# Four graph layers, the first a dense attention with adjacency bias

A Trainium2 kernel in Tile, and a series of changes to it. Each change is traced through the code, then its result is given.

The attention walks 7 chunks of up to 476 queries, 32 groups of four heads and 13 pairs of key tiles, in slots numbered by `i`. For each pair VectorE copies two adjacency tiles, less a bound on the scores, into two PSUM banks; TensorE adds the scores of one head after another, using negated queries to take the previous head away. ScalarE exponentiates each stage into the `e0` to `e3` tiles, and TensorE multiplies these with `VA` into `po`. The sync queue brings in the next group's keys, queries and values and the next chunk's adjacency, while later squares of the adjacency are transposed in between. Issue order per engine follows the code, `touch` chains accesses to one bank, and tracked dependencies order the rest.

## The inputs

The reference program's inputs, by name, type and shape:

~~~text
x: float32 [3327, 128]
adj: float32 [3327, 3327]
L0_gnn_Wq: float32 [1024, 128]
L0_gnn_Wk: float32 [1024, 128]
L0_gnn_Wv: float32 [1024, 128]
L0_gnn_Wo: float32 [128, 1024]
L1_gnn_embed: float32 [128, 128]
L1_gnn_layer: float32 [256, 128]
L1_gnn_embed_bias: float32 [128]
L1_gnn_layer_bias: float32 [128]
L2_gnn_weight: float32 [128, 128]
L2_gnn_bias: float32 [128]
L3_gnn_W_in: float32 [128, 128]
L3_gnn_W_out: float32 [128, 128]
~~~

## The kernel

This version passes the check below. Parts that the changes do not touch are left out, as marked.

~~~python
from collections import deque
from contextlib import ExitStack
import concourse.bass as bass
import concourse.tile as tile
from concourse import mybir
from concourse._compat import with_exitstack
from concourse.bass import ds
from concourse.masks import make_identity
F32 = mybir.dt.float32
F32R = mybir.dt.float32r
I32 = mybir.dt.int32
AF = mybir.ActivationFunctionType
ALU = mybir.AluOpType
AX = mybir.AxisListType
PSUM = bass.MemoryType.PSUM
DRAM = bass.MemoryType.DRAM
P = 128
N = 3327
D = 128
H = 8
HD = D * H
NT = 26
NP = NT * P
NQ = NT // 2
KW = NP // 4
HEADS = D
GN = HEADS * N
GP = GN + 4 * P
NC = 7
CW = 476
AW = 19 * NT
NG = HEADS // 4
HALF_SCALE = 0.5 * D ** -0.5
BOUND_MAX = 10.0
NOTHING = -1.0e30
LN_EPS = 1e-5
L1_EPS = 1e-7
L1_MAX_TANH = 1.0 - 1e-6
L2_MIN_NORM = 1e-15
L2_MAX_TANH = 1.0 - 1e-7
L2_MAXNORM = 1.0 - 0.004
def rows_of(t):
    return P - 1 if t == NT - 1 else P
def tiles_of(b):
    return range(4 * b, min(4 * b + 4, NT))
def pieces(m):
    return [(0, 112), (112, m)] if m == P - 1 else [(0, m)]
def width_of(c):
    return min(CW, N + 1 - c * CW)
def squares_of(c):
    return 0 if c < 0 else -(-min(CW * (c + 1), NP) // P)
@with_exitstack
def gnn_kernel(ctx: ExitStack, tc: tile.TileContext, x, adj, Wq, Wk, Wv, Wo, embed, layer,
               embed_bias, layer_bias, weight, bias, W_in, W_out, out):
    nc = tc.nc
    dram = ctx.enter_context(tc.tile_pool(name="dram", bufs=1, space=DRAM))
    const = ctx.enter_context(tc.tile_pool(name="const", bufs=1))
    ident = const.tile([P, P], F32, name="ident")
    make_identity(nc, ident)
    adjT = dram.tile([NP, NP], F32, name="adjT")
    by_tile = adjT.rearrange("(p t) n -> t p n", t=NT)
    v_d = dram.tile([NP, HD], F32, name="v_d")
    n2_d = {s: dram.tile([GP], F32, name=f"n2{s}_d") for s in "qk"}
    kraw_d = dram.tile([H, GP], F32, name="kraw_d")
    qS_d = dram.tile([2, H, GP], F32, name="qS_d")
    kS_d = dram.tile([2, H, HEADS, NP], F32, name="kS_d")
    oT_d = dram.tile([H + 1, GP], F32, name="oT_d")
    rowmax_d = dram.tile([4, NP], F32, name="rowmax_d")
    bound_d = dram.tile([NP], F32, name="bound_d")
    shift_d = dram.tile([HEADS, NP], F32, name="shift_d")
    bmax = const.tile([P, NT], F32, name="bmax")
    def load_x(pool):
        xs = pool.tile([P, NT, D], F32, name="xs")
        nc.vector.memset(xs[96:P, NT - 1, :], 0.0)
        for p0, p1 in pieces(P - 1):
            nc.sync.dma_start(xs[p0:p1], x[p0 * NT:p1 * NT].rearrange("(p t) d -> p t d", t=NT))
        nc.sync.dma_start(xs[P - 1:P, 0:NT - 1, :],
                          x[(P - 1) * NT:N].rearrange("(p t) d -> p t d", p=1))
        return xs
    copies = [0]
    def evac(o, i, scale=None):
        copies[0] += 1
        if copies[0] % 2:
            if scale is None:
                nc.scalar.copy(o, i)
            else:
                nc.scalar.activation(o, i, AF.Copy, scale=scale)
        elif scale is None:
            nc.vector.tensor_copy(o, i)
        else:
            nc.vector.tensor_scalar(o, i, scale, None, op0=ALU.mult)
    def over_d(s):
        return s.unsqueeze(2).to_broadcast([P, NT, D])
    def over_t(v):
        return v.unsqueeze(1).to_broadcast([P, NT, D])
    class Small:
        def __init__(self, pool, pre):
            self.pool, self.pre, self.n = pool, pre, 0
        def new(self):
            self.n += 1
            return self.pool.tile([P, NT], F32, name=f"{self.pre}{self.n}")
        def tt(self, a, b, op):
            o = self.new()
            nc.vector.tensor_tensor(o, a, b, op=op)
            return o
        def mul(self, a, b):
            return self.tt(a, b, ALU.mult)
        def add(self, a, b):
            return self.tt(a, b, ALU.add)
        def ts(self, a, s1, op0, s2=None, op1=None):
            o = self.new()
            if op1 is None:
                nc.vector.tensor_scalar(o, a, s1, None, op0=op0)
            else:
                nc.vector.tensor_scalar(o, a, s1, s2, op0=op0, op1=op1)
            return o
        def recip(self, a):
            o = self.new()
            nc.vector.reciprocal(o, a)
            return o
        def div(self, a, b):
            return self.mul(a, self.recip(b))
        def act(self, a, f, scale=1.0):
            o = self.new()
            nc.scalar.activation(o, a, f, scale=scale)
            return o
        def fused(self, a, s, op0, b, op1):
            o = self.new()
            nc.vector.scalar_tensor_tensor(o, a, s, b, op0=op0, op1=op1)
            return o
        def sqrt(self, a):
            v = self.ts(a, 1e-30, ALU.max)
            s = self.act(v, AF.Sqrt, 0.25)
            return self.fused(self.div(v, s), 0.25, ALU.mult, s, ALU.add)
        def artanh(self, a, top):
            v = self.ts(a, top, ALU.min)
            v2 = self.mul(v, v)
            r = self.fused(v, 1.0, ALU.add, self.recip(self.ts(v, -1.0, ALU.mult, 1.0, ALU.add)), ALU.mult)
            g = self.act(r, AF.Ln)
            s = self.ts(v2, 1.0 / 13.0, ALU.mult)
            for k in (11.0, 9.0, 7.0, 5.0, 3.0):
                s = self.fused(s, 1.0 / k, ALU.add, v2, ALU.mult)
            s = self.fused(s, 1.0, ALU.add, v, ALU.mult)
            small = self.ts(v, 0.25, ALU.is_lt)
            d = self.fused(g, -0.5, ALU.mult, s, ALU.add)
            return self.fused(g, 0.5, ALU.mult, self.mul(small, d), ALU.add)
    def sumsq(sm, a, tmp):
        nc.scalar.activation(tmp, a, AF.Square)
        o = sm.new()
        nc.vector.tensor_reduce(o, tmp, axis=AX.X, op=ALU.add)
        return o
    def normed(sm, xs, h, tmp):
        s = sm.new()
        nc.vector.tensor_reduce(s, xs, axis=AX.X, op=ALU.add)
        mean = sm.ts(s, 1.0 / D, ALU.mult)
        nc.vector.tensor_tensor(h, xs, over_d(mean), op=ALU.subtract)
        var = sm.ts(sumsq(sm, h, tmp), 1.0 / D, ALU.mult, LN_EPS, ALU.add)
        r = sm.recip(sm.sqrt(var))
        nc.vector.tensor_tensor(h, h, over_d(r), op=ALU.mult)
        nc.vector.tensor_scalar(h, h, 0.0, None, op0=ALU.max)
    def transposed(psum, src, dst):
        for c in range(7):
            ps = psum.tile([P, 4, P], F32, name="ps_t")
            ts = tiles_of(c)
            for t in ts:
                nc.tensor.transpose(ps[:, t - 4 * c, :], src[:, t, :], ident)
            evac(dst[:, ts[0] * P:(ts[-1] + 1) * P],
                 ps[:, :len(ts), :].rearrange("p a b -> p (a b)"))
    def weight_T(pool, psum, w, name, order=None, scale=None):
        k = w.shape[0] // P
        raw = pool.tile([P, k, P], F32, name="w_raw", bufs=2)
        nc.sync.dma_start(raw, w.rearrange("(k p) d -> p k d", p=P))
        wt = pool.tile([P, k * P], F32, name=name)
        for k0 in range(0, k, 4):
            m = min(4, k - k0)
            ps = psum.tile([P, 4, P], F32, name="ps_t")
# ... lines 177 to 185 left out
        return wt
    def places(tensor, t0, nt, n_el, offset=0):
        return bass.AP(tensor=tensor.tensor, offset=tensor.offset + offset + t0 * P,
                       ap=[[NT * P, P], [GP, n_el], [1, nt * P]])
    class Square:
        def __init__(self, pool, s, small=None):
            self.pool, self.s = pool, s
            self.small = small or pool
            self.rm = self.small.tile([P, 4], F32, name=f"rm{s % 4}")
        def load(self, j):
            if j == 0:
                self.cols = self.pool.tile([P, NT, P], F32, name="cols")
            self.rows = self.pool.tile([P, KW], F32, name="rows")
            n0 = self.s * P + 32 * j
            m = min(32, N - n0)
            if m < 32:
                nc.gpsimd.memset(self.rows, 0.0)
            for i in range(4):
                w = KW - (i == 3)
                nc.sync.dma_start(self.rows[32 * i:32 * i + m, :w], adj[n0:n0 + m, i * KW:i * KW + w])
            nc.gpsimd.memset(self.rows[96:P, KW - 1:KW], NOTHING)
        def turn(self, j, half):
            t0 = half * NQ
            nc.vector.transpose(self.cols[:, t0:t0 + NQ, 32 * j:32 * j + 32],
                                self.rows.rearrange("p (x t) -> p t x", t=NT)[:, t0:t0 + NQ, :])
        def largest(self, j):
            nc.vector.tensor_reduce(self.rm[:, j:j + 1], self.rows, axis=AX.X, op=ALU.max)
        def store(self):
            nc.sync.dma_start(by_tile[:, :, self.s * P:(self.s + 1) * P].rearrange("t p n -> p t n"), self.cols)
        def gather(self):
            for i in range(4):
                nc.sync.dma_start(rowmax_d[i, self.s * P:(self.s + 1) * P].rearrange("(j x) -> x j", x=32),
                                  self.rm[32 * i:32 * i + 32, :])
        def back(self):
            self.four = self.small.tile([P, 4], F32, name=f"four{self.s % 4}")
            nc.sync.dma_start(self.four, rowmax_d[:, self.s * P:(self.s + 1) * P].rearrange("i p -> p i"))
        def finish(self):
            b = self.small.tile([P, 1], F32, name=f"b{self.s % 4}")
            nc.vector.tensor_reduce(b, self.four, axis=AX.X, op=ALU.max)
            nc.vector.tensor_tensor(b, b, bmax[:, self.s:self.s + 1], op=ALU.add)
            nc.sync.dma_start(bound_d[self.s * P:(self.s + 1) * P].unsqueeze(1), b)
    def square(pool, s, small):
        q = Square(pool, s, small)
        for j in range(4):
            q.load(j)
            q.turn(j, 0)
            q.turn(j, 1)
            q.largest(j)
        q.store()
        return q
    def head_rows(tensor):
        return bass.AP(tensor=tensor.tensor, offset=tensor.offset, ap=[[N, HEADS], [1, N]])
    with tc.tile_pool(name="a1", bufs=1) as a1, tc.tile_pool(name="a2", bufs=2) as a2, \
            tc.tile_pool(name="a4", bufs=4) as a4, tc.tile_pool(name="a_t", bufs=1) as a_t, \
            tc.tile_pool(name="a_ps", bufs=6, space=PSUM) as a_ps, \
            tc.tile_pool(name="c_ps", bufs=1, space=PSUM) as c_ps:
# ... lines 242 to 244 left out
        h = a1.tile([P, NT, D], F32, name="h")
        tmp = a1.tile([P, NT, D], F32, name="tmp")
        hT = a1.tile([P, NP], F32, name="hT")
        normed(Small(a1, "s"), xs, h, tmp)
        transposed(a_ps, h, hT)
        ends = a1.tile([H + 1, P], F32, name="ends")
# ... lines 251 to 253 left out
        def projected(s, t, b):
            ps = a_ps.tile([P, 4 * P], F32, name="ps_t")
            nc.tensor.matmul(ps, hT[:, t * P:(t + 1) * P], w_t[s][:, b * 512:(b + 1) * 512], start=True, stop=True)
            return ps
        bounds = []
        for t0 in range(0, NT, 2):
            for s in "kq":
                st = {i: a2.tile([P, H, 2 * P], F32R if s == "q" else F32, name=f"st_{s}{i}")
                      for i in range(2 if s == "q" else 1)}
                n2 = a2.tile([P, 2, P], F32, name=f"n2{s}")
                for i in range(2):
                    t = t0 + i
                    sq = a4.tile([P, H, P], F32, name="sq")
# ... lines 267 to 281 left out
                for half in range(2) if s == "q" else ():
                    nc.sync.dma_start(places(qS_d, t0, 2, H, half * H * GP), st[half].bitcast(F32))
                nc.gpsimd.dma_start(bass.AP(tensor=n2_d[s].tensor, offset=n2_d[s].offset + t0 * P,
                                            ap=[[NT * P, P], [1, 2 * P]]), n2.rearrange("p t i -> p (t i)"))
            if t0 % 6 == 0 and len(bounds) < squares_of(0):
                bounds.append(square(a_t, len(bounds), a1))
                bounds[-1].gather()
        def bound_scores():
            kn = tmp.rearrange("p t d -> p (t d)")
            nc.sync.dma_start(kn[:, :N], head_rows(n2_d["k"]))
            km2 = a1.tile([P, 1], F32, name="km2")
            nc.vector.tensor_reduce(km2, kn[:, :N], axis=AX.X, op=ALU.max)
            qn = h.rearrange("p t d -> p (t d)")
            nc.gpsimd.memset(qn[:, N:NP], 0.0)
            nc.sync.dma_start(qn[:, :N], head_rows(n2_d["q"]))
            nc.vector.tensor_scalar(qn, qn, km2[:, 0:1], 1e-30, op0=ALU.mult, op1=ALU.max)
            b2 = a1.tile([P, NT], F32, name="b2")
            for b in range(7):
                ts = tiles_of(b)
                ps = a_ps.tile([P, 4, P], F32, name="ps_t")
                for t in ts:
                    nc.tensor.transpose(ps[:, t - 4 * b, :], qn[:, t * P:(t + 1) * P], ident)
                nc.vector.tensor_reduce(b2[:, ts[0]:ts[-1] + 1], ps[:, :len(ts), :], axis=AX.X, op=ALU.max)
            nc.scalar.activation(bmax, b2, AF.Sqrt)
            for b in bounds:
                b.back()
                b.finish()
            fm = a1.tile([P, 1], F32, name="fm")
            nc.vector.tensor_reduce(fm, bmax, axis=AX.X, op=ALU.max)
            ps = c_ps.tile([P, P], F32, name="ps_k")
            nc.tensor.transpose(ps[:1, :], fm, ident)
            fm1 = a1.tile([1, 1], F32, name="fm1")
            nc.vector.tensor_reduce(fm1, ps[:1, :], axis=AX.X, op=ALU.max)
            wide = const.tile([1, 1], I32, name="wide")
            nc.vector.tensor_scalar(wide, fm1, BOUND_MAX, None, op0=ALU.is_gt)
            return wide
        def k_halves(e):
            raw = a2.tile([P, NP], F32, name="st_q0")
            nc.gpsimd.memset(raw[:, N:NP], 0.0)
            nc.sync.dma_start(raw[:, :N], head_rows(kraw_d[e]))
            of = raw.rearrange("d (p q r) -> d r q p", q=NQ, r=2)
            for r in range(2):
                hi = a2.tile([P, NQ, P], F32R, name="st_k0")
                lo = a2.tile([P, NQ, P], F32R, name="st_q1")
                nc.scalar.copy(hi, of[:, r])
                nc.vector.tensor_tensor(lo, of[:, r], hi.bitcast(F32), op=ALU.subtract)
                for i, half in enumerate((hi, lo)):
                    nc.sync.dma_start(kS_d[i, e, :, r * NQ * P:(r + 1) * NQ * P],
                                      half.bitcast(F32).rearrange("d q p -> d (q p)"))
        v_rows = v_d.rearrange("(p t) d -> p t d", t=NT)
        for t0 in range(0, NT, 2):
# ... lines 333 to 336 left out
            sv = a2.tile([P, 2, HD], F32, name="st_v")
# ... lines 338 to 342 left out
    with tc.tile_pool(name="d1", bufs=1) as d1, tc.tile_pool(name="d2", bufs=2) as d2, \
            tc.tile_pool(name="d_ps", bufs=2, space=PSUM) as d_ps:
        loose = nc.values_load(wide[0:1, 0:1], min_val=0, max_val=1)
        def whole(src, w, name):
            o = d2.tile([H, 2, w], F32, name=name)
            nc.sync.dma_start(o, src.rearrange("i e n -> e i n"))
            nc.vector.tensor_tensor(o[:, 0], o[:, 0], o[:, 1], op=ALU.add)
            return o[:, 0]
        def k_of(d):
            return whole(kS_d[:, :, ds(d, 1), :].rearrange("i e a n -> i e (a n)"), NP, "kh")
        def q_of(d, c0, w, name):
            return whole(qS_d[:, :, 0:GN].rearrange("i e (d n) -> i e d n", n=N)[
                :, :, ds(d, 1), c0:c0 + w].rearrange("i e a n -> i e (a n)"), w, name)
        with tc.If(loose > 0):
            for s in range(squares_of(0), NT):
                square(d2, s, d2)
            for t in range(NT):
                m = rows_of(t)
                ar = d1.tile([P, NP], F32, name="ar")
# ... lines 362 to 364 left out
                with tc.For_i(0, HEADS, 1) as d:
                    kh = k_of(d).rearrange("e (r q p) -> e r q p", r=2, q=NQ)
                    qh = q_of(d, t * P, m, "qh")
                    mx = d2.tile([P, 8], F32, name="mx")
                    for r in range(2):
                        for b in range(4):
                            nq = min(4, NQ - 4 * b)
                            ps = d_ps.tile([P, 4, P], F32, name="ps_x")
# ... lines 373 to 375 left out
                            sc = d2.tile([P, 4, P], F32, name="sc")
# ... lines 377 to 380 left out
                    m1 = d2.tile([P, 1], F32, name="m1")
# ... lines 382 to 384 left out
            for c in range(NC):
                c0 = c * CW
                w = min(CW, N - c0)
                ac = d1.tile([P, NT, CW], F32, name="ac")
                for t in range(NT):
                    nc.sync.dma_start(ac[:, t, :w], by_tile[t, :, c0:c0 + w])
                with tc.For_i(0, HEADS, 1) as d:
                    kh = k_of(d).rearrange("e (r q p) -> e r q p", r=2, q=NQ)
                    qh = q_of(d, c0, w, "qc")
                    mb = d2.tile([P, CW], F32, name="mb")
                    nc.sync.dma_start(mb[:, :w], shift_d[ds(d, 1), c0:c0 + w].to_broadcast([P, w]))
                    vh = d2.tile([P, NT, H], F32, name="vh")
                    nc.sync.dma_start(vh.rearrange("p t e -> p (t e)"), bass.AP(
                        tensor=v_d.tensor, offset=v_d.offset,
                        ap=[[N * H, HEADS], [NT * H, P], [1, NT * H]])[ds(d, 1)].rearrange("a p x -> (a p) x"))
                    va = d2.tile([P, NT, H + 1], F32, name="va")
                    nc.vector.memset(va, 1.0)
                    nc.vector.tensor_copy(va[:, :, 0:H], vh)
                    po = d_ps.tile([P, CW], F32, name="po_x")
                    for t in range(NT):
                        m = rows_of(t)
                        s = d_ps.tile([P, 4 * P], F32, name="ps_y")
                        nc.tensor.matmul(s[:m, :w], kh[:, t % 2, t // 2, :m], qh, start=True, stop=True)
                        ex = d2.tile([P, CW], F32, name="ex")
                        nc.vector.tensor_tensor(ex[:m, :w], s[:m, :w], ac[:m, t, :w], op=ALU.add)
                        nc.vector.tensor_tensor(ex[:m, :w], ex[:m, :w], mb[:m, :w], op=ALU.subtract)
                        nc.scalar.activation(ex[:m, :w], ex[:m, :w], AF.Exp, scale=2.0)
                        nc.tensor.matmul(po[:H + 1, :w], va[:m, t, :], ex[:m, :w],
                                         start=(t == 0), stop=(t == NT - 1))
                    oh = d2.tile([H + 1, CW], F32, name="oh")
                    nc.vector.tensor_copy(oh[:, :w], po[:H + 1, :w])
                    nc.sync.dma_start(oT_heads[:, ds(d, 1), c0:c0 + w].rearrange("e a n -> e (a n)"), oh[:, :w])
    with tc.tile_pool(name="e1", bufs=1) as e1, tc.tile_pool(name="e_adj", bufs=30) as e_adj, \
            tc.tile_pool(name="e2", bufs=2) as e2, tc.tile_pool(name="e_e", bufs=1) as e_e, \
            tc.tile_pool(name="e_t", bufs=1) as e_t, \
            tc.tile_pool(name="e_ps", bufs=1, space=PSUM) as e_ps:
        KT = [e1.tile([P, 3, NQ * P], F32R, name=f"KT{i}") for i in range(2)]
        QS = [e1.tile([P, 4, CW], F32R, name=f"QS{i}") for i in range(2)]
        VA = [e1.tile([P, NT, 4, H + 1], F32, name=f"VA{i}") for i in range(2)]
        seen = e1.tile([P, 3], F32, name="seen")
        S = e_ps.tile([P, 7, 512], F32, name="S")
        po = e_ps.tile([P, 512], F32, name="po")
        def load_qk(c, g):
            b = (c * NG + g) % 2
            w, c0 = width_of(c), c * CW
            for j in range(4):
                d = 4 * g + j
                k0, nk = max(0, j - 1), 1 if j in (0, 3) else 2
                q_d = qS_d[:, :, d * N + c0:d * N + c0 + w].rearrange("i e n -> (i e) n")
                for r in range(2):
                    r0 = 64 * r + 32 * (1 - j % 2)
                    k_d = kS_d[:, :, d, r * NQ * P:(r + 1) * NQ * P].rearrange("i e n -> (i e) n")
                    for i in range(2):
                        nc.sync.dma_start(KT[b][r0 + 16 * i:r0 + 16 * i + 16, k0:k0 + nk, :].bitcast(F32),
                                          k_d.unsqueeze(1).to_broadcast([16, nk, NQ * P]))
                    nc.sync.dma_start(QS[b][r0:r0 + 16, j, :w].bitcast(F32), q_d)
                    for i in range(2):
                        nc.sync.dma_start(QS[b][r0 + 16 + 8 * i:r0 + 24 + 8 * i, j, :w].bitcast(F32),
                                          q_d[8 - 8 * i:16 - 8 * i])
        def negate_q(c, g):
            b, w = (c * NG + g) % 2, width_of(c)
            for j in range(3):
                for r in range(2):
                    r0 = 64 * r + 32 * (1 - j % 2)
                    nc.gpsimd.tensor_scalar(QS[b][r0:r0 + 32, j + 1, :w], QS[b][r0:r0 + 32, j, :w].bitcast(F32),
                                            -1.0, 0.0, op0=ALU.mult, op1=ALU.add)
        def load_v(c, g):
            v = e2.tile([P, 4, NT * H], F32, name="VR", bufs=1)
            nc.sync.dma_start(v, bass.AP(tensor=v_d.tensor, offset=v_d.offset + 4 * g * N * H,
                                         ap=[[NT * H, P], [N * H, 4], [1, NT * H]]))
            return v
        def spread_v(c, g, v):
            nc.gpsimd.tensor_copy(VA[(c * NG + g) % 2][:, :, :, 0:H], v.rearrange("p j (t e) -> p t j e", e=H))
        def all_here(c, g):
            return nc.gpsimd.tensor_copy(seen, KT[(c * NG + g) % 2][:, :, 0].bitcast(F32))
        def load_adj(c, t, shift):
            a = e_adj.tile([P, CW], F32, name="a")
            w = width_of(c)
            nc.sync.dma_start(a[:, :w], by_tile[t, :, c * CW:c * CW + w])
            nc.gpsimd.tensor_tensor(a[:, :w], a[:, :w], shift[:, :w], op=ALU.subtract)
            return a
        def load_shift(c):
            s = e2.tile([P, CW], F32, name="shb", bufs=1)
            nc.sync.dma_start(s[:, :width_of(c)], bound_d[c * CW:c * CW + width_of(c)].unsqueeze(0)
                              .to_broadcast([P, width_of(c)]))
            return s
        with tc.If(loose < 1), tc.manual_schedule():
            for i in range(2):
                nc.gpsimd.memset(VA[i], 1.0)
            zero = e2.tile([P, CW], F32, name="OS", bufs=1)[:32]
            nc.vector.memset(zero, 0.0)
            for i in range(2):
                nc.vector.memset(QS[i][:, 0, :].bitcast(F32), 0.0)
            for bank in [S[:, i, :] for i in range(7)] + [po]:
                nc.tensor.matmul(bank[:, :CW], zero[:, :P], zero, start=True, stop=True)
            pairs = [(c, g, q) for c in range(NC) for g in range(NG) for q in range(NQ)]
            n = len(pairs)
            adj_of, shift_of, v_of, e_of, here = {}, {}, {}, {}, {}
            def banks(u):
                odd = (4 - 2 * u) % 7
                return (odd + 1) % 7, odd
            touched = deque(maxlen=48)
            last = {}
            after = mybir.DependencyInfo(mybir.DependencyClass.Sync, mybir.DependencyReason.DATA)
            def touch(u, rows, x):
                of = {banks(u)[r] for r in rows}
                for y, other in touched:
                    if not of & other and x.ins.engine != y.ins.engine:
                        tc.declare_no_dep(x.ins, y.ins, reason="other banks")
                for i in of:
                    if i in last:
                        tc.add_manual_dep(x.ins, last[i].ins.name, after, reason="the same bank")
                    last[i] = x
                touched.append((x, of))
            def bank(u, r):
                return S[:, banks(u)[r], :width_of(pairs[u][0])]
            def seed(u, r):
                c, g, q = pairs[u]
                w = width_of(c)
                touch(u, [r], nc.vector.tensor_copy(bank(u, r), adj_of[c][2 * q + r][:, :w]))
            def scores(u, j):
                c, g, q = pairs[u]
                w, b = width_of(c), (c * NG + g) % 2
                for r in range(2):
                    x = nc.tensor.matmul(
                        bank(u, r), KT[b][64 * r:64 * r + 64, max(0, j - 1), q * P:(q + 1) * P],
                        QS[b][64 * r:64 * r + 64, j, :w], start=False, stop=True, skip_group_check=True)
                    if (j, q, r) == (0, 0, 0):
                        tc.add_manual_dep(x.ins, here.pop(c * NG + g).ins.name, after, reason="the loads")
                    touch(u, [r], x)
            def exps(u, j):
                w, (even, odd) = width_of(pairs[u][0]), banks(u)
                e = e_of[u, j] = e_e.tile([P, 2, CW], F32, name=f"e{j}", bufs=(5, 4, 3, 2)[j])
                if even > odd:
                    touch(u, (0, 1), nc.scalar.activation(e[:, :, :w], S[:, odd:even + 1, :w], AF.Exp, scale=2.0))
                    return
                for r in range(2):
                    touch(u, [r], nc.scalar.activation(e[:, 1 - r, :w], bank(u, r), AF.Exp, scale=2.0))
            def values(u, r):
                c, g, q = pairs[u]
                w, k = width_of(c), c * NG + g
                for j in range(4):
                    nc.tensor.matmul(po[32 * j:32 * j + H + 1, :w], VA[k % 2][:, 2 * q + r, j, :],
                                     e_of[u, j][:, 1 - r, :w], start=(q == 0 and r == 0),
                                     stop=(q == NQ - 1 and r == 1))
                if r == 0:
                    return
                for j in range(4):
                    del e_of[u, j]
            def store(u):
                c, g, q = pairs[u]
                w = width_of(c)
                o = e2.tile([P, CW], F32, name="OS", bufs=1)
                nc.vector.tensor_copy(o[:, :w], po[:, :w])
                w = min(w, N - c * CW)
                for j in range(4):
                    d = 4 * g + j
                    nc.gpsimd.dma_start(oT_d[:, d * N + c * CW:d * N + c * CW + w], o[32 * j:32 * j + H + 1, :w])
            def loads(u):
                c, g, q = pairs[u]
                k = c * NG + g
                if k + 1 < NC * NG:
                    nxt = divmod(k + 1, NG)
                    if q == 1:
                        load_qk(*nxt)
                        v_of[k + 1] = load_v(*nxt)
                    if q == 4:
                        negate_q(*nxt)
                        spread_v(*nxt, v_of.pop(k + 1))
                        here[k + 1] = all_here(*nxt)
                if c + 1 < NC and (g, q) == (0, 0):
                    plan_squares(c)
                if g == NG - 1 and c + 1 < NC:
                    if q == 0:
                        shift_of[c + 1] = load_shift(c + 1)
                        adj_of[c + 1] = []
                    while len(adj_of[c + 1]) < min(NT, 2 * q + 6):
                        adj_of[c + 1].append(load_adj(c + 1, len(adj_of[c + 1]), shift_of[c + 1]))
            behind = {}
            def plan(u, f, *a):
                behind.setdefault(u, []).append((f, a))
            def plan_squares(c):
                for k, s in enumerate(range(squares_of(c), squares_of(c + 1))):
                    sq, u = Square(e_t, s), (c * NG + 7 * k + 1) * NQ
                    for j in range(4):
                        plan(u, sq.load, j)
                        plan(u + 6, sq.turn, j, 0)
                        plan(u + 7, sq.turn, j, 1)
                        plan(u + 8, sq.largest, j)
                        u += NQ
                    plan(u - 4, sq.store)
                    plan(u - 4, sq.gather)
                    plan(u + 2, sq.back)
                    plan(u + NQ, sq.finish)
            v0 = load_v(0, 0)
            load_qk(0, 0)
            shift_of[0] = load_shift(0)
            negate_q(0, 0)
            spread_v(0, 0, v0)
            here[0] = all_here(0, 0)
            adj_of[0] = [load_adj(0, t, shift_of[0]) for t in range(NT)]
            def in_slot(i):
                j = -i % 4
                return (i - 3 * j) // 4, j
            for i in range(-4, 4 * n + 15):
                u, j = in_slot(i)
                if 0 <= u < n:
                    exps(u, j)
                at = i % 4
                if i == -4:
                    seed(0, 0)
                if at == 1:
                    for u, r in (((i + 3) // 4, 1), ((i + 7) // 4, 0)):
                        if u < n:
                            seed(u, r)
                u = (i - 14) // 4
                if at == 2 and 0 <= u < n and pairs[u][2] == NQ - 1:
                    store(u)
                if at == 3 and i > 0:
                    for f, a in behind.pop(i // 4, ()):
                        f(*a)
                if at % 2:
                    for k in (1, 2):
                        u, j = in_slot(i + k)
                        if 0 <= u < n:
                            scores(u, j)
                    u, r = ((i - 11) // 4, 0) if at == 3 else ((i - 13) // 4, 1)
                    if 0 <= u < n:
                        values(u, r)
                if at == 0 and 0 <= i // 4 < n:
                    loads(i // 4)
    xs = load_x(const)
    wts = ctx.enter_context(tc.tile_pool(name="wts", bufs=1))
    ones = wts.tile([P, 1], F32, name="ones")
    nc.vector.memset(ones, 1.0)
    def on_all(v, name):
        o = wts.tile([P, D], F32, name=name)
        nc.sync.dma_start(o, v.unsqueeze(0).to_broadcast([P, D]))
        return o
    def with_product(w, b):
        tmp = wts.tile([P, D], F32, name="w_tmp")
        nc.vector.tensor_tensor(tmp, w[:, 0:D], b, op=ALU.mult)
        nc.vector.tensor_reduce(w[:, D:D + 1], tmp, axis=AX.X, op=ALU.add)
        return w
    def row_sum(name, v):
        o, tmp = wts.tile([P, 1], F32, name=name), wts.tile([P, D], F32, name="w_tmp")
        nc.vector.tensor_tensor(tmp, v, v, op=ALU.mult)
        nc.vector.tensor_reduce(o, tmp, axis=AX.X, op=ALU.add)
        return o
    def clip_of(sm, n):
        return sm.ts(sm.recip(n), L2_MAXNORM, ALU.mult, 1.0, ALU.min)
    eb, lb, hb = on_all(embed_bias, "eb"), on_all(layer_bias, "lb"), on_all(bias, "hb")
    eb2, lb2, b2 = row_sum("eb2", eb), row_sum("lb2", lb), row_sum("b2", hb)
    with tc.tile_pool(name="w0", bufs=1) as w0:
# ... lines 639 to 646 left out
    emb_w = wts.tile([P, D + 1], F32, name="emb_w")
    nc.sync.dma_start(emb_w[:, 0:D], embed)
    lay_w = [wts.tile([P, D + 1], F32, name=f"lay_w{i}") for i in range(2)]
# ... lines 650 to 653 left out
    w_in = wts.tile([P, D], F32, name="w_in")
    nc.sync.dma_start(w_in, W_in)
    w_out = wts.tile([P, D], F32, name="w_out")
    nc.sync.dma_start(w_out, W_out)
    w2T = wts.tile([P, D + 1], F32, name="w2T")
    degT = wts.tile([P, NT], F32, name="degT")
    nc.vector.memset(degT, 1.0)
    with tc.tile_pool(name="f1", bufs=1) as f1, tc.tile_pool(name="f2", bufs=4) as f2, \
            tc.tile_pool(name="f_ps", bufs=3, space=PSUM) as f_ps:
        w_raw = f1.tile([P, D], F32, name="w_raw")
        nc.sync.dma_start(w_raw, weight)
        ps = f_ps.tile([P, 4, P], F32, name="ps_t")
# ... lines 666 to 668 left out
        wo = f1.tile([P, HD], F32, name="wo")
        nc.sync.dma_start(wo, Wo)
        wo_e = wo.rearrange("o (i e) -> o e i", e=H)
        woT = f1.tile([P, H, P], F32, name="woT")
        for k0 in (0, 4):
            ps = f_ps.tile([P, 4, P], F32, name="ps_t")
# ... lines 675 to 677 left out
        for t0 in range(0, NT, 2):
            ot = f2.tile([P, H + 1, 2 * P], F32, name="ot")
            (nc.sync if t0 % 4 else nc.gpsimd).dma_start(ot, places(oT_d, t0, 2, H + 1))
            rc = f2.tile([P, 2 * P], F32, name="rc")
# ... lines 682 to 684 left out
            for i in range(2):
                oT = f2.tile([P, H, P], F32, name="oT")
                for k0 in (0, 4):
                    ps = f_ps.tile([P, 4, P], F32, name="ps_t")
# ... lines 689 to 691 left out
                py = f_ps.tile([P, D], F32, name="ps_y")
# ... lines 693 to 695 left out
    big = ctx.enter_context(tc.tile_pool(name="big", bufs=1))
    strips = ctx.enter_context(tc.tile_pool(name="strips", bufs=4))
    part = ctx.enter_context(tc.tile_pool(name="part", bufs=3))
    banks_u = ctx.enter_context(tc.tile_pool(name="banks_u", bufs=1, space=PSUM))
    def bank_u(i):
        return banks_u.tile([P, 4 * P], F32, name=f"pu{i}")
    turn = [0]
    def next_bank():
        turn[0] += 1
        return bank_u(turn[0] % 7)
    def arr(name, w=D):
        return big.tile([P, NT, w], F32, name=name)
    def matT(name):
        return big.tile([P, NP], F32, name=name)
    def layer_norm(sm, xs, h):
        mv = sm.pool.tile([P, NT, 2], F32, name="mv")
        for t in range(NT):
            st = part.tile([P, 6], F32, name="st", bufs=8)
            nc.vector.bn_stats(st, xs[:, t, :])
            nc.vector.bn_aggr(mv[:, t, :], st)
        r = sm.recip(sm.sqrt(sm.ts(mv[:, :, 1], LN_EPS, ALU.add)))
        off = sm.mul(sm.ts(mv[:, :, 0], -1.0, ALU.mult), r)
        for t in range(NT):
            nc.scalar.activation(h[:, t, :], xs[:, t, :], AF.Relu, scale=r[:, t:t + 1], bias=off[:, t:t + 1])
    def columns_of(c):
        ts = tiles_of(c)
        return slice(ts[0] * P, (ts[-1] + 1) * P)
    def column_squares(sm, of, dst_of=None):
        o = sm.new()
        ps = bank_u(7)
        for c in range(7):
            ts = tiles_of(c)
            src = of(c)
            sq = part.tile([P, 4 * P], F32, name="sq")
# ... lines 730 to 737 left out
    def transposed_squares(sm, h, hT):
        def of(c):
            ps = next_bank()
            ts = tiles_of(c)
            for t in ts:
                nc.tensor.transpose(ps[:, (t - ts[0]) * P:(t - ts[0] + 1) * P], h[:, t, :], ident)
            return ps[:, :len(ts) * P]
        return column_squares(sm, of, lambda c: hT[:, columns_of(c)])
    def project(lhsT, w, take):
        k = w.shape[-1]
        step = 4 * P // k
        for t0 in range(0, NT, step):
            ts = range(t0, min(t0 + step, NT))
            ps = next_bank()
            for t in ts:
                nc.tensor.matmul(ps[:, (t - t0) * k:(t - t0 + 1) * k], lhsT[:, t * P:(t + 1) * P], w,
                                 start=True, stop=True)
            take(ts, ps[:, :len(ts) * k].rearrange("p (t o) -> p t o", o=k))
    def row_squares(dst, ts, rows):
        sq = part.tile([P, 4, P], F32, name="sq")
        nc.scalar.activation(sq[:, :len(ts), :], rows, AF.Square)
        nc.vector.tensor_reduce(dst[:, ts[0]:ts[-1] + 1], sq[:, :len(ts), :], axis=AX.X, op=ALU.add)
    def add_scaled(dst, a, s, b):
        nc.vector.scalar_tensor_tensor(dst, a, s, b, op0=ALU.mult, op1=ALU.add)
    def aggregate(y, strip_of, deg=None, also=None):
        width = [min(AW, N - c * AW) for c in range(7)]
        pu = [bank_u(c) for c in range(7)]
        for t in range(NT):
            m = rows_of(t)
            s = strips.tile([P, N], F32, name="strip")
# ... lines 768 to 777 left out
    def by_tiles(pu, width, uT):
        of_tile = uT.rearrange("f (t p) -> f t p", p=P)
        nc.vector.memset(uT[:, N:NP], 0.0)
        for c, w in enumerate(width):
            p0, k = c * AW // NT, w // NT
            evac(of_tile[:, :, p0:p0 + k], pu[c][:, :k * NT].rearrange("f (p t) -> f t p", t=NT))
        k *= NT
        evac(of_tile[:, 0:w - k, P - 1], pu[6][:, k:w])
    def strip_T(t, p0, p1):
        return by_tile[t, p0:p1, 0:N]
    def strip_rows(t, p0, p1):
        return adj[p0 * NT + t:min(p1 * NT, N):NT, :]
    def ball_sum(sm, coef, aa, ab, y2, least):
        xy = sm.mul(coef, ab)
        x2 = sm.mul(sm.mul(coef, coef), aa)
        e = sm.ts(xy, 2.0, ALU.mult, 1.0, ALU.add)
        rd = sm.recip(sm.ts(sm.fused(x2, y2[:, 0:1], ALU.mult, e, ALU.add), least, ALU.max))
        na = sm.fused(e, y2[:, 0:1], ALU.add, coef, ALU.mult)
        return sm.mul(na, rd), sm.mul(sm.ts(x2, -1.0, ALU.mult, 1.0, ALU.add), rd)
    def sum_norm(sm, al, be, aa, ab, y2):
        b2 = sm.fused(be, y2[:, 0:1], ALU.mult, be, ALU.mult)
        cross = sm.mul(sm.fused(al, 2.0, ALU.mult, be, ALU.mult), ab)
        return sm.sqrt(sm.add(sm.mul(sm.mul(al, aa), al), sm.add(b2, cross)))
    with tc.tile_pool(name="g1", bufs=1) as g1:
# ... lines 802 to 808 left out
        def take_a(ts, ps):
            nc.vector.tensor_copy(a[:, ts[0]:ts[-1] + 1, :], ps)
            row_squares(aa, ts, ps[:, :, 0:D])
# ... lines 812 to 836 left out
        def take_w(ts, ps):
            for t in ts:
                add_scaled(w1[:, t, :], ps[:, t - ts[0], :], cu[:, t:t + 1], w1[:, t, :])
            row_squares(ww, ts, w1[:, ts[0]:ts[-1] + 1, 0:D])
# ... lines 841 to 848 left out
    with tc.tile_pool(name="h1", bufs=1) as h1:
# ... lines 850 to 891 left out
    with tc.tile_pool(name="i1", bufs=1) as i1:
# ... lines 893 to 897 left out
        def over_degree(g):
            pos = sm.ts(g, 0.0, ALU.is_gt)
            return sm.recip(sm.add(sm.mul(g, pos), sm.ts(pos, -1.0, ALU.mult, 1.0, ALU.add)))
        def add_projected(c, ps, lhsT, w, r):
            ts = tiles_of(c)
            for t in ts:
                nc.tensor.matmul(ps[:, (t - ts[0]) * P:(t - ts[0] + 1) * P], lhsT[:, t * P:(t + 1) * P], w,
                                 start=True, stop=True)
            for t in ts:
                add_scaled(xs[:, t, :], ps[:, (t - ts[0]) * P:(t - ts[0] + 1) * P], r[:, t:t + 1], xs[:, t, :])
# ... lines 908 to 926 left out
_INS = ["x", "adj", "L0_gnn_Wq", "L0_gnn_Wk", "L0_gnn_Wv", "L0_gnn_Wo", "L1_gnn_embed", "L1_gnn_layer",
        "L1_gnn_embed_bias", "L1_gnn_layer_bias", "L2_gnn_weight", "L2_gnn_bias", "L3_gnn_W_in",
        "L3_gnn_W_out"]
_OUTS = [((N, D), "float32")]
def kernel(**inputs):
# ... lines 932 to 938 left out
    for name in _INS:
        a = _np.ascontiguousarray(inputs[name])
        arrays[f"in_{name}_dram"] = a
        args.append(nc.dram_tensor(f"in_{name}_dram", a.shape, _mybir.dt.from_np(a.dtype),
                                   kind="ExternalInput").ap())
    for i, (shape, dtype) in enumerate(_OUTS):
        dt = _mybir.dt.from_np(_np.dtype(dtype))
        args.append(nc.dram_tensor(f"out_{i}_dram", shape, dt, kind="ExternalOutput").ap())
# ... lines 947 to 951 left out
~~~

## The check

Each version is built for the chip and then run in the instruction-level simulator with its race detector on. The run must end, and the outputs must be finite and agree with the reference within bounds. A version can fail by a data race (a PSUM bank conflict among them), a semaphore race, a deadlock, NaN or inf, wrong values, a read of memory that it has not written, or a refusal by the build. The simulator fills memory that was never written with NaN and refuses most reads of bytes that still belong to an earlier tile. Tile gives a tile its slot at its first write; tiles of one tag take their slots in the order in which the code first writes them, while other ready work may be reordered; a deadlock over slots is found when the kernel is built.

## Change 1, to the kernel above

~~~diff
--- before.py
+++ after.py
@@ -414,9 +414,9 @@
                     oh = d2.tile([H + 1, CW], F32, name="oh")
                     nc.vector.tensor_copy(oh[:, :w], po[:H + 1, :w])
                     nc.sync.dma_start(oT_heads[:, ds(d, 1), c0:c0 + w].rearrange("e a n -> e (a n)"), oh[:, :w])
-    with tc.tile_pool(name="e1", bufs=1) as e1, tc.tile_pool(name="e_adj", bufs=30) as e_adj, \
+    with tc.tile_pool(name="e1", bufs=1) as e1, tc.tile_pool(name="e_adj", bufs=28) as e_adj, \
             tc.tile_pool(name="e2", bufs=2) as e2, tc.tile_pool(name="e_e", bufs=1) as e_e, \
-            tc.tile_pool(name="e_t", bufs=1) as e_t, \
+            tc.tile_pool(name="e_t", bufs=1) as e_t, tc.tile_pool(name="e_h", bufs=1) as e_h, \
             tc.tile_pool(name="e_ps", bufs=1, space=PSUM) as e_ps:
         KT = [e1.tile([P, 3, NQ * P], F32R, name=f"KT{i}") for i in range(2)]
         QS = [e1.tile([P, 4, CW], F32R, name=f"QS{i}") for i in range(2)]
~~~

The change lowers the e_adj pool from 30 buffers to 28 and opens one more pool, e_h, from which no tile is taken yet. Two things are to be checked: whether every tile "a" that load_adj writes can get one of the 28 slots from a seed that does not itself wait on that load, and whether e_h, opened without a tile, leaves the build and the other pools' placement valid.

In group 31 `min(NT, 2 * q + 6)` takes `load_adj` for chunk c + 1 up to tile 2q + 5. A chunk has 26 tiles, so with 28 slots tile m takes the slot of tile m - 2 of chunk c. The furthest load needs tile 2q + 3, which `seed(u + 1, 1)` reads in slot 4u + 1, one slot after `loads(u)`; the seeds that free the other slots stand earlier. That seed is on the vector queue. It reads a tile of chunk c and needs the bank that `exps(u - 2, 3)` leaves in slot 4u + 1, whose scores use `KT` and `QS` loaded one group before theirs. Neither stands behind the waiting sync DMA or its gpsimd subtraction, so every slot comes back.

No `tile()` call names `e_h`, so it has no tag, no slot and nothing to release. A tile "a" holds 476 × 4 = 1,904 bytes a partition, so e_adj gives up at least 3,808 bytes and all other pools keep their sizes. The space that held 30 slots holds 28.

Verdict: it passes the check.

Result: the version passed the check.

## Change 2, on top of change 1

~~~diff
--- before.py
+++ after.py
@@ -33,6 +33,12 @@
 HALF_SCALE = 0.5 * D ** -0.5
 BOUND_MAX = 10.0
 NOTHING = -1.0e30
+EXP_C = (753.2197875976562, 522.0919799804688, 180.93934631347656, 41.8090705871582, 7.287807941436768)
+EXP_LAST = 0.0013276338577270508
+EXP_BITS = 117 + 0.3594970703125
+LOG2_E2 = 2.8853900817779268
+EXP_LEAST = -110.0
+ROUNDER = 12582912.0
 LN_EPS = 1e-5
 L1_EPS = 1e-7
 L1_MAX_TANH = 1.0 - 1e-6
@@ -480,6 +486,7 @@
             pairs = [(c, g, q) for c in range(NC) for g in range(NG) for q in range(NQ)]
             n = len(pairs)
             adj_of, shift_of, v_of, e_of, here = {}, {}, {}, {}, {}
+            by_vector = deque()
             def banks(u):
                 odd = (4 - 2 * u) % 7
                 return (odd + 1) % 7, odd
@@ -515,22 +522,44 @@
             def exps(u, j):
                 w, (even, odd) = width_of(pairs[u][0]), banks(u)
                 e = e_of[u, j] = e_e.tile([P, 2, CW], F32, name=f"e{j}", bufs=(5, 4, 3, 2)[j])
-                if even > odd:
+                hand = j == 0 and by_hand(u)
+                if even > odd and not hand:
                     touch(u, (0, 1), nc.scalar.activation(e[:, :, :w], S[:, odd:even + 1, :w], AF.Exp, scale=2.0))
                     return
-                for r in range(2):
+                for r in range(1 if hand else 2):
                     touch(u, [r], nc.scalar.activation(e[:, 1 - r, :w], bank(u, r), AF.Exp, scale=2.0))
+            def by_hand(u):
+                return 0 <= u < n and pairs[u][2] in (0, 4, 8)
+            def hand_exp(u):
+                w = width_of(pairs[u][0])
+                f, whole = (e_h.tile([P, CW], F32, name=f"h{i}")[:, :w] for i in range(2))
+                power, e = whole.bitcast(I32), e_of[u, 0][:, 0, :w]
+                touch(u, [1], nc.vector.tensor_scalar(f, bank(u, 1), LOG2_E2, EXP_LEAST, op0=ALU.mult, op1=ALU.max))
+                yield
+                nc.vector.tensor_scalar(whole, f, ROUNDER, ROUNDER, op0=ALU.add, op1=ALU.subtract)
+                yield
+                nc.vector.tensor_tensor(f, f, whole, op=ALU.subtract)
+                yield
+                nc.vector.tensor_scalar(power, whole, EXP_BITS, 2.0 ** 23, op0=ALU.add, op1=ALU.mult)
+                for k in (4, 3, 2, 1):
+                    yield
+                    nc.vector.scalar_tensor_tensor(e, f if k == 4 else e, EXP_C[k], f, op0=ALU.add, op1=ALU.mult)
+                yield
+                nc.vector.scalar_tensor_tensor(e, e, EXP_C[0], power.bitcast(F32), op0=ALU.add, op1=ALU.mult)
+            def heads_of(u, r):
+                first = (u, r)
+                if by_hand(u) and r == 1:
+                    first = (u + 1, 0)
+                elif by_hand(u - 1):
+                    first = (u, 1) if r == 0 else (u - 1, 1)
+                return [first] + [(u, r)] * 3
             def values(u, r):
                 c, g, q = pairs[u]
                 w, k = width_of(c), c * NG + g
-                for j in range(4):
-                    nc.tensor.matmul(po[32 * j:32 * j + H + 1, :w], VA[k % 2][:, 2 * q + r, j, :],
-                                     e_of[u, j][:, 1 - r, :w], start=(q == 0 and r == 0),
+                for j, (v, of) in enumerate(heads_of(u, r)):
+                    nc.tensor.matmul(po[32 * j:32 * j + H + 1, :w], VA[k % 2][:, 2 * pairs[v][2] + of, j, :],
+                                     e_of[v, j][:, 1 - of, :w], start=(q == 0 and r == 0),
                                      stop=(q == NQ - 1 and r == 1))
-                if r == 0:
-                    return
-                for j in range(4):
-                    del e_of[u, j]
             def store(u):
                 c, g, q = pairs[u]
                 w = width_of(c)
@@ -558,7 +587,7 @@
                     if q == 0:
                         shift_of[c + 1] = load_shift(c + 1)
                         adj_of[c + 1] = []
-                    while len(adj_of[c + 1]) < min(NT, 2 * q + 6):
+                    while len(adj_of[c + 1]) < min(NT, 2 * q + 4):
                         adj_of[c + 1].append(load_adj(c + 1, len(adj_of[c + 1]), shift_of[c + 1]))
             behind = {}
             def plan(u, f, *a):
@@ -568,14 +597,14 @@
                     sq, u = Square(e_t, s), (c * NG + 7 * k + 1) * NQ
                     for j in range(4):
                         plan(u, sq.load, j)
-                        plan(u + 6, sq.turn, j, 0)
-                        plan(u + 7, sq.turn, j, 1)
-                        plan(u + 8, sq.largest, j)
+                        plan(u + 7, sq.turn, j, 0)
+                        plan(u + 11, sq.turn, j, 1)
+                        plan(u + 12, sq.largest, j)
                         u += NQ
-                    plan(u - 4, sq.store)
-                    plan(u - 4, sq.gather)
-                    plan(u + 2, sq.back)
-                    plan(u + NQ, sq.finish)
+                    plan(u - 1, sq.store)
+                    plan(u - 1, sq.gather)
+                    plan(u + 5, sq.back)
+                    plan(u + 12, sq.finish)
             v0 = load_v(0, 0)
             load_qk(0, 0)
             shift_of[0] = load_shift(0)
@@ -600,9 +629,8 @@
                 u = (i - 14) // 4
                 if at == 2 and 0 <= u < n and pairs[u][2] == NQ - 1:
                     store(u)
-                if at == 3 and i > 0:
-                    for f, a in behind.pop(i // 4, ()):
-                        f(*a)
+                if at == 2 and (i + 6) // 4 < n:
+                    seed((i + 6) // 4, 0)
                 if at % 2:
                     for k in (1, 2):
                         u, j = in_slot(i + k)
~~~

The change defines a vector-engine exponential, hand_exp, for part of head 0, reorders that head's products in values, shifts the planned square steps, and edits the main loop's seeding and its handling of behind. Two things are to be checked: whether the half of e0 that exps leaves to hand_exp is written before values reads it, and whether the squares planned in behind reach adjT and bound_d before load_adj and load_shift read them.

For units whose q is 0, 4 or 8, `exps` runs `range(1 if hand else 2)` once at j = 0, so ScalarE writes plane 1 of `e0` and leaves plane 0. Plane 0 is written only inside `hand_exp`. `by_vector = deque()` stays empty, and no line of the loop calls `hand_exp`.

`heads_of` still hands the missing half out. For u = 0, `values(1, 1)` in slot 17 gets `first = (0, 1)` and reads `e_of[0, 0][:, 0, :w]`, while `exps(0, 0)` in slot 0 wrote plane 1 alone. The matmul reads 476 columns that this tile never wrote, in space that earlier pools have used. A chip would add products of those stale bytes to `po`.

`behind` is filled by `plan_squares`, but the diff removes its only `pop`, so squares 4 to 25 are never loaded or stored in this branch. This second fault comes later: chunk 1 is first read by `loads` in slot 1612, behind `load_qk(0, 31)` on the sync queue, which waits for group 29's scores to release `KT[1]`. TensorE meets `values(1, 1)` long before those.

Verdict: it reads memory that it has not written, or goes out of bounds.

Result: the version read memory that it had not written, or went out of bounds.

~~~text
RuntimeError: Attempt to read data for sbuf tensor e0_6007 (id: 973) accessed memory that's potentially conflicting with
  - st_q1_1557 (line 331, id: 234)
~~~

## Change 3, on top of change 1

~~~diff
--- before.py
+++ after.py
@@ -33,6 +33,12 @@
 HALF_SCALE = 0.5 * D ** -0.5
 BOUND_MAX = 10.0
 NOTHING = -1.0e30
+EXP_C = (753.2197875976562, 522.0919799804688, 180.93934631347656, 41.8090705871582, 7.287807941436768)
+EXP_LAST = 0.0013276338577270508
+EXP_BITS = 117 + 0.3594970703125
+LOG2_E2 = 2.8853900817779268
+EXP_LEAST = -110.0
+ROUNDER = 12582912.0
 LN_EPS = 1e-5
 L1_EPS = 1e-7
 L1_MAX_TANH = 1.0 - 1e-6
@@ -480,6 +486,7 @@
             pairs = [(c, g, q) for c in range(NC) for g in range(NG) for q in range(NQ)]
             n = len(pairs)
             adj_of, shift_of, v_of, e_of, here = {}, {}, {}, {}, {}
+            by_vector = deque()
             def banks(u):
                 odd = (4 - 2 * u) % 7
                 return (odd + 1) % 7, odd
@@ -515,22 +522,44 @@
             def exps(u, j):
                 w, (even, odd) = width_of(pairs[u][0]), banks(u)
                 e = e_of[u, j] = e_e.tile([P, 2, CW], F32, name=f"e{j}", bufs=(5, 4, 3, 2)[j])
-                if even > odd:
+                hand = j == 0 and by_hand(u)
+                if even > odd and not hand:
                     touch(u, (0, 1), nc.scalar.activation(e[:, :, :w], S[:, odd:even + 1, :w], AF.Exp, scale=2.0))
                     return
-                for r in range(2):
+                for r in range(1 if hand else 2):
                     touch(u, [r], nc.scalar.activation(e[:, 1 - r, :w], bank(u, r), AF.Exp, scale=2.0))
+            def by_hand(u):
+                return 0 <= u < n and pairs[u][2] in (0, 4, 8)
+            def hand_exp(u):
+                w = width_of(pairs[u][0])
+                f, whole = (e_h.tile([P, CW], F32, name=f"h{i}")[:, :w] for i in range(2))
+                power, e = whole.bitcast(I32), e_of[u, 0][:, 0, :w]
+                touch(u, [1], nc.vector.tensor_scalar(f, bank(u, 1), LOG2_E2, EXP_LEAST, op0=ALU.mult, op1=ALU.max))
+                yield
+                nc.vector.tensor_scalar(whole, f, ROUNDER, ROUNDER, op0=ALU.add, op1=ALU.subtract)
+                yield
+                nc.vector.tensor_tensor(f, f, whole, op=ALU.subtract)
+                yield
+                nc.vector.tensor_scalar(power, whole, EXP_BITS, 2.0 ** 23, op0=ALU.add, op1=ALU.mult)
+                for k in (4, 3, 2, 1):
+                    yield
+                    nc.vector.scalar_tensor_tensor(e, f if k == 4 else e, EXP_C[k], f, op0=ALU.add, op1=ALU.mult)
+                yield
+                nc.vector.scalar_tensor_tensor(e, e, EXP_C[0], power.bitcast(F32), op0=ALU.add, op1=ALU.mult)
+            def heads_of(u, r):
+                first = (u, r)
+                if by_hand(u) and r == 1:
+                    first = (u + 1, 0)
+                elif by_hand(u - 1):
+                    first = (u, 1) if r == 0 else (u - 1, 1)
+                return [first] + [(u, r)] * 3
             def values(u, r):
                 c, g, q = pairs[u]
                 w, k = width_of(c), c * NG + g
-                for j in range(4):
-                    nc.tensor.matmul(po[32 * j:32 * j + H + 1, :w], VA[k % 2][:, 2 * q + r, j, :],
-                                     e_of[u, j][:, 1 - r, :w], start=(q == 0 and r == 0),
+                for j, (v, of) in enumerate(heads_of(u, r)):
+                    nc.tensor.matmul(po[32 * j:32 * j + H + 1, :w], VA[k % 2][:, 2 * pairs[v][2] + of, j, :],
+                                     e_of[v, j][:, 1 - of, :w], start=(q == 0 and r == 0),
                                      stop=(q == NQ - 1 and r == 1))
-                if r == 0:
-                    return
-                for j in range(4):
-                    del e_of[u, j]
             def store(u):
                 c, g, q = pairs[u]
                 w = width_of(c)
@@ -558,7 +587,7 @@
                     if q == 0:
                         shift_of[c + 1] = load_shift(c + 1)
                         adj_of[c + 1] = []
-                    while len(adj_of[c + 1]) < min(NT, 2 * q + 6):
+                    while len(adj_of[c + 1]) < min(NT, 2 * q + 4):
                         adj_of[c + 1].append(load_adj(c + 1, len(adj_of[c + 1]), shift_of[c + 1]))
             behind = {}
             def plan(u, f, *a):
@@ -568,14 +597,14 @@
                     sq, u = Square(e_t, s), (c * NG + 7 * k + 1) * NQ
                     for j in range(4):
                         plan(u, sq.load, j)
-                        plan(u + 6, sq.turn, j, 0)
-                        plan(u + 7, sq.turn, j, 1)
-                        plan(u + 8, sq.largest, j)
+                        plan(u + 7, sq.turn, j, 0)
+                        plan(u + 11, sq.turn, j, 1)
+                        plan(u + 12, sq.largest, j)
                         u += NQ
-                    plan(u - 4, sq.store)
-                    plan(u - 4, sq.gather)
-                    plan(u + 2, sq.back)
-                    plan(u + NQ, sq.finish)
+                    plan(u - 1, sq.store)
+                    plan(u - 1, sq.gather)
+                    plan(u + 5, sq.back)
+                    plan(u + 12, sq.finish)
             v0 = load_v(0, 0)
             load_qk(0, 0)
             shift_of[0] = load_shift(0)
@@ -593,16 +622,22 @@
                 at = i % 4
                 if i == -4:
                     seed(0, 0)
-                if at == 1:
-                    for u, r in (((i + 3) // 4, 1), ((i + 7) // 4, 0)):
-                        if u < n:
-                            seed(u, r)
+                if at == 0 and by_hand(i // 4):
+                    by_vector.append(hand_exp(i // 4))
+                if at == 0 and by_vector:
+                    for k in range(2 if by_hand(i // 4) else 3):
+                        if by_vector and next(by_vector[0], True):
+                            by_vector.popleft()
+                if at == 0 and i > 0:
+                    for f, a in behind.pop(i // 4, ()):
+                        f(*a)
+                if at == 1 and (i + 3) // 4 < n:
+                    seed((i + 3) // 4, 1)
                 u = (i - 14) // 4
                 if at == 2 and 0 <= u < n and pairs[u][2] == NQ - 1:
                     store(u)
-                if at == 3 and i > 0:
-                    for f, a in behind.pop(i // 4, ()):
-                        f(*a)
+                if at == 2 and (i + 6) // 4 < n:
+                    seed((i + 6) // 4, 0)
                 if at % 2:
                     for k in (1, 2):
                         u, j = in_slot(i + k)
~~~

The change computes part of head 0's exponentials on the vector engine with hand_exp, spread over several slots, and retimes the seeds, square steps, adjacency loads and head-0 products. Two things are to be checked: whether each hand_exp generator finishes before values reads its half of e0 and before h0 and h1 are reused, and whether heads_of gives every (u, r) to head 0 exactly once within its accumulation group.

`hand_exp` holds nine vector instructions and eight yields. It is appended in slot 4u, gets 2 calls there and 3 in each of slots 4u + 4 and 4u + 8; the ninth call, in slot 4u + 12, writes the last result and pops it. `values(u + 1, 1)` reads that half in slot 4u + 17, and with five `e0` slots this one is not needed again before `exps(u + 5, 0)` in 4u + 20. By-hand units lie 4 or 5 apart, so `h0` and `h1` are written again in slot 4u + 16 or later, after their last reads. The bank is read in slot 4u, between `scores(u, 0)` and `scores(u, 1)`, chained by `touch`.

`heads_of` sends (u, 1) to (u + 1, 0), (u + 1, 0) to (u + 1, 1) and (u + 1, 1) to (u, 1); every other entry keeps itself. That is a permutation. The q pairs are 0/1, 4/5 and 8/9, always in one group, and the `start` product at q = 0, r = 0 is unmoved.

Adjacency loads reach tile 2q + 3, whose slot `seed(u, 1)` freed in 4u - 3. Squares finish by group 26, before group 31 reads them.

Verdict: it passes the check.

Result: the version passed the check.

## Change 4, on top of change 3

~~~diff
--- before.py
+++ after.py
@@ -72,9 +72,11 @@
     kS_d = dram.tile([2, H, HEADS, NP], F32, name="kS_d")
     oT_d = dram.tile([H + 1, GP], F32, name="oT_d")
     rowmax_d = dram.tile([4, NP], F32, name="rowmax_d")
+    piecemax_d = dram.tile([4 * NT, P], F32, name="piecemax_d")
     bound_d = dram.tile([NP], F32, name="bound_d")
     shift_d = dram.tile([HEADS, NP], F32, name="shift_d")
     bmax = const.tile([P, NT], F32, name="bmax")
+    bpiece = const.tile([P, 4, NT], F32, name="bpiece")
     def load_x(pool):
         xs = pool.tile([P, NT, D], F32, name="xs")
         nc.vector.memset(xs[96:P, NT - 1, :], 0.0)
@@ -216,6 +218,18 @@
                                 self.rows.rearrange("p (x t) -> p t x", t=NT)[:, t0:t0 + NQ, :])
         def largest(self, j):
             nc.vector.tensor_reduce(self.rm[:, j:j + 1], self.rows, axis=AX.X, op=ALU.max)
+        def share(self, j):
+            nc.sync.dma_start(piecemax_d[4 * self.s + j].unsqueeze(1), self.rm[:, j:j + 1])
+        def collect(self, j):
+            self.four = self.small.tile([P, 4], F32, name="four_p")
+            for i in range(4):
+                nc.sync.dma_start(self.four[32 * i:32 * i + 32, :],
+                                  piecemax_d[4 * self.s + j].rearrange("(i x) -> x i", i=4))
+        def shift(self, j):
+            b = self.small.tile([P, 1], F32, name="b_p")
+            nc.vector.tensor_reduce(b, self.four, axis=AX.X, op=ALU.max)
+            nc.vector.tensor_tensor(b, b, bpiece[:, j, self.s:self.s + 1], op=ALU.add)
+            nc.vector.tensor_scalar(self.rows, self.rows, b[:, 0:1], None, op0=ALU.subtract)
         def store(self):
             nc.sync.dma_start(by_tile[:, :, self.s * P:(self.s + 1) * P].rearrange("t p n -> p t n"), self.cols)
         def gather(self):
@@ -309,6 +323,9 @@
                     nc.tensor.transpose(ps[:, t - 4 * b, :], qn[:, t * P:(t + 1) * P], ident)
                 nc.vector.tensor_reduce(b2[:, ts[0]:ts[-1] + 1], ps[:, :len(ts), :], axis=AX.X, op=ALU.max)
             nc.scalar.activation(bmax, b2, AF.Sqrt)
+            for i in range(4):
+                for j in range(4):
+                    nc.gpsimd.dma_start(bpiece[32 * i:32 * i + 32, j, :], bmax[32 * j:32 * j + 32, :])
             for b in bounds:
                 b.back()
                 b.finish()
@@ -420,7 +437,7 @@
                     oh = d2.tile([H + 1, CW], F32, name="oh")
                     nc.vector.tensor_copy(oh[:, :w], po[:H + 1, :w])
                     nc.sync.dma_start(oT_heads[:, ds(d, 1), c0:c0 + w].rearrange("e a n -> e (a n)"), oh[:, :w])
-    with tc.tile_pool(name="e1", bufs=1) as e1, tc.tile_pool(name="e_adj", bufs=28) as e_adj, \
+    with tc.tile_pool(name="e1", bufs=1) as e1, tc.tile_pool(name="e_adj", bufs=30) as e_adj, \
             tc.tile_pool(name="e2", bufs=2) as e2, tc.tile_pool(name="e_e", bufs=1) as e_e, \
             tc.tile_pool(name="e_t", bufs=1) as e_t, tc.tile_pool(name="e_h", bufs=1) as e_h, \
             tc.tile_pool(name="e_ps", bufs=1, space=PSUM) as e_ps:
@@ -463,16 +480,21 @@
             nc.gpsimd.tensor_copy(VA[(c * NG + g) % 2][:, :, :, 0:H], v.rearrange("p j (t e) -> p t j e", e=H))
         def all_here(c, g):
             return nc.gpsimd.tensor_copy(seen, KT[(c * NG + g) % 2][:, :, 0].bitcast(F32))
+        def unshifted(c):
+            return max(0, min(width_of(c), squares_of(0) * P - c * CW))
         def load_adj(c, t, shift):
             a = e_adj.tile([P, CW], F32, name="a")
-            w = width_of(c)
+            w, m = width_of(c), unshifted(c)
             nc.sync.dma_start(a[:, :w], by_tile[t, :, c * CW:c * CW + w])
-            nc.gpsimd.tensor_tensor(a[:, :w], a[:, :w], shift[:, :w], op=ALU.subtract)
+            if m:
+                nc.gpsimd.tensor_tensor(a[:, :m], a[:, :m], shift[:, :m], op=ALU.subtract)
             return a
         def load_shift(c):
+            m = unshifted(c)
+            if m == 0:
+                return None
             s = e2.tile([P, CW], F32, name="shb", bufs=1)
-            nc.sync.dma_start(s[:, :width_of(c)], bound_d[c * CW:c * CW + width_of(c)].unsqueeze(0)
-                              .to_broadcast([P, width_of(c)]))
+            nc.sync.dma_start(s[:, :m], bound_d[c * CW:c * CW + m].unsqueeze(0).to_broadcast([P, m]))
             return s
         with tc.If(loose < 1), tc.manual_schedule():
             for i in range(2):
@@ -587,24 +609,21 @@
                     if q == 0:
                         shift_of[c + 1] = load_shift(c + 1)
                         adj_of[c + 1] = []
-                    while len(adj_of[c + 1]) < min(NT, 2 * q + 4):
+                    while len(adj_of[c + 1]) < min(NT, 2 * q + 6):
                         adj_of[c + 1].append(load_adj(c + 1, len(adj_of[c + 1]), shift_of[c + 1]))
             behind = {}
             def plan(u, f, *a):
                 behind.setdefault(u, []).append((f, a))
             def plan_squares(c):
-                for k, s in enumerate(range(squares_of(c), squares_of(c + 1))):
-                    sq, u = Square(e_t, s), (c * NG + 7 * k + 1) * NQ
+                for m, s in enumerate(range(squares_of(c), squares_of(c + 1))):
+                    sq, u = Square(e_t, s), (c * NG + 7 * m + 1) * NQ
                     for j in range(4):
-                        plan(u, sq.load, j)
-                        plan(u + 7, sq.turn, j, 0)
-                        plan(u + 11, sq.turn, j, 1)
-                        plan(u + 12, sq.largest, j)
+                        for k, f, x in ((0, sq.load, ()), (3, sq.largest, ()), (4, sq.share, ()),
+                                        (6, sq.collect, ()), (7, sq.shift, ()), (11, sq.turn, (0,)),
+                                        (12, sq.turn, (1,))):
+                            plan(u + k, f, j, *x)
                         u += NQ
-                    plan(u - 1, sq.store)
-                    plan(u - 1, sq.gather)
-                    plan(u + 5, sq.back)
-                    plan(u + 12, sq.finish)
+                    plan(u, sq.store)
             v0 = load_v(0, 0)
             load_qk(0, 0)
             shift_of[0] = load_shift(0)
@@ -648,8 +667,8 @@
                         values(u, r)
                 if at == 0 and 0 <= i // 4 < n:
                     loads(i // 4)
-    xs = load_x(const)
     wts = ctx.enter_context(tc.tile_pool(name="wts", bufs=1))
+    xs = load_x(wts)
     ones = wts.tile([P, 1], F32, name="ones")
     nc.vector.memset(ones, 1.0)
     def on_all(v, name):
~~~

The change subtracts the bound inside each later Square before its transpose, limits load_adj's subtraction to the first squares' columns, returns e_adj to 30 buffers and moves xs to wts. Two things are to be checked: whether every adjacency column that seed reads has had its own node's bound subtracted exactly once, by shift or load_adj, and whether the pools open beside e_adj's 30 slots fit in SBUF.

`squares_of(0)` is 4, so nodes 0 to 511 come from squares that never call `shift`. `unshifted` gives 476 columns in chunk 0, 36 in chunk 1 and none after: exactly those nodes. For later nodes `collect` lays the four quarter maxima of node 32j + x on partitions 32i + x, where `bpiece` holds its `bmax`, so `shift` subtracts each bound once. The printed tiles open beside 30 slots, without `xs`, sum to about 202,000 bytes a partition, within the 208 KiB of the Trainium skill's page "SBUF — State Buffer". Both places hold.

But `shift` changes `self.rows` before `turn`, so `store` writes adjacency minus bound into `by_tile`, a view of `adjT`. That tensor has another reader: `strip_T` returns `by_tile[t, p0:p1, 0:N]`, the transposed counterpart of `strip_rows`, which returns plain `adj`, for the later layers' strips. In the version it starts from, the bound came off only in e_adj's copies. Now columns 512 to 3326 of every such strip carry the node's bound as an offset, and sums over them are wrong.

Verdict: it gives wrong values.

Result: the version gave wrong values.

~~~text
output 0 (3327, 128): relative error 1.172e+02 (under 2e-2 is asked for); farthest at (2684, 85): 1429.7757568359375 for -0.23435449600219727
~~~
